# A change to a kernel

A Trainium2 kernel in raw Bass. Each change is traced through the code before it is run; then its result is given, and at the end why.

## The inputs

From the reference program:

~~~python
kernel_name = 'mk_conv_seq_d2_conv_nchw256_7ca1c2'
~~~

The reference program's inputs, by name, type and shape:

~~~text
x: float32 [4, 256, 64, 64]
L0_conv_w1: float32 [16, 256]
L0_conv_b1: float32 [16]
L1_conv_weights: float32 [256, 256, 3, 3]
L1_conv_gamma: float32 [256]
L1_conv_beta: float32 [256]
~~~

## The kernel

This version passes the check below. Parts that the changes do not touch are left out, as marked.

~~~python
from contextlib import ExitStack
import numpy as np
import concourse.bass as bass
from concourse import mybir
F32 = mybir.dt.float32
F32R = mybir.dt.float32r
BF16 = mybir.dt.bfloat16
I16 = mybir.dt.int16
ALU = mybir.AluOpType
ACT = mybir.ActivationFunctionType
AX = mybir.AxisListType
ds = bass.ds
NB, C, H, W = 4, 256, 64, 64
N = H * W
CT = C // 128
KF = 16
SPLIT_A = (1, 1, 2, 2, 1, 3)
SPLIT_B = (1, 2, 1, 2, 3, 1)
KE = KF * len(SPLIT_A)
KS = KE + 3
MT = N // 128
QC = 256
QT = QC // 128
CH = N // QC
GM = 4
G = MT // GM
RP = 4
SC = 512
SCN = QT * N // SC
SL = N // 512
XB = 3
XQ = SL
PROJECT_AT = (2, 4)
WC = 4
DEN = 10.0
EPS = 1e-5
TAPS = 9
PW = W + 2
UR = 16
UN = H // UR
UP = UR // 2
VK = 4
VLEN = VK * CT * UP * PW
PADLEN = CT * (UR + 2) * PW
def items_of(parts):
    out = []
    for g in range(G):
        if "scan" in parts:
            out += [(g, 0, "scan", 0), (g, 0, "scan", 1)]
        if g == 0:
            out += [(g, 4, "back", 0)]
        if g == 1 and "last" not in parts:
            out += [(g, 4, "shift", 0)]
        if "project" in parts and g in PROJECT_AT:
            out += [(g, 4, "project", PROJECT_AT.index(g))]
    steps = [[] for _ in range(G)]
    for n, (g, *item) in enumerate(out):
        steps[g].append((*item, n % 2))
    return steps
def walk(eng, chunk):
    with eng.Fori(0, NB - 1) as b:
# ... lines 62 to 68 left out
        chunk(b, CH - 2, ("scan", "scan_next"))
        chunk(b, CH - 1, ("scan", "scan_next", "border"))
    chunk(NB - 1, 0, ("scan", "fresh"))
    with eng.Fori(1, WC) as j:
        chunk(NB - 1, j, ("scan",))
    chunk(NB - 1, WC, ("scan", "weights"))
    with eng.Fori(WC + 1, CH - 2) as j:
        chunk(NB - 1, j, ("scan",))
    chunk(NB - 1, CH - 2, ("alpha",))
    chunk(NB - 1, CH - 1, ("last",))
def v_view(t):
    return t[:, 0:VLEN].rearrange("p (k c r w) -> p k c r w", k=VK, c=CT, w=PW)
def pad_view(t):
    return t[:, 0:PADLEN // 2].bitcast(BF16).rearrange("p (c r w) -> p c r w", c=CT, w=PW)
def load_x2(sp, x2d, b, to, sems):
    view = x2d.rearrange("(t p n) -> t p n", p=128, n=CT * QC)
    per = CH // UN
    for k in range(UN):
        for c in range(CT):
            t0 = 1 + b * CH + k * per
            sp.dma_start(to[:, c, k * UR * W:(k + 1) * UR * W].rearrange("p (j n) -> p j n", n=QC),
                         view[t0:t0 + per, :, c * QC:(c + 1) * QC].rearrange("j p n -> p j n")
                         ).then_inc(sems[k], 16)
def sign_unit(nc, act, b, u, r, r_in, due, pads, signed, tiles=range(CT)):
    lo, hi = max(u * UR - 1, 0), min((u + 1) * UR + 1, H)
    for k in range(lo // UR, (hi - 1) // UR + 1):
        act.wait_ge(r_in[k], due)
    row = lo - (u * UR - 1)
    for c in tiles:
        nc.scalar.activation(pads[u % 2][:, c, row:row + hi - lo, 1:1 + W],
                             r[:, c, lo * W:hi * W].rearrange("p (h w) -> p h w", w=W),
                             ACT.Sign).then_inc(signed, 1)
def transform_unit(nc, pad, v, v_done):
    d = [pad[:, :, k:k + 2 * UP - 1:2, :] for k in range(4)]
    nc.gpsimd.tensor_tensor(v[:, 0], d[0], d[2], ALU.subtract)
    nc.gpsimd.tensor_tensor(v[:, 1], d[1], d[2], ALU.add)
    nc.gpsimd.tensor_tensor(v[:, 2], d[2], d[1], ALU.subtract)
    nc.gpsimd.tensor_tensor(v[:, 3], d[1], d[3], ALU.subtract).then_inc(v_done, 1)
def attention(nc, x, xt, w1r, cols, ident, wn, wt, x2d, shared):
    xn, An, Bn, fw, tab, wk, x2s, al, sems = shared
    w_in, w_signed, wk_done, al_done, r0_in, pad_zero, signed, v_done, x2_stored = sems
    Fp, f1, f2 = fw[:, 0:512], fw[:, 512:768].bitcast(BF16), fw[:, 768:1024].bitcast(BF16)
    ta, tb = tab[:, 0:512], tab[:, 512:1024]
    pads = [pad_view(fw), pad_view(tab)]
    V = [v_view(An), v_view(Bn)]
    sw = [xn[:, c, TAPS * C:TAPS * C * 3 // 2].bitcast(BF16).rearrange("p (t o) -> p t o", o=C) for c in range(CT)]
    with ExitStack() as ctx:
        def sb(name, shape, dt):
            return ctx.enter_context(nc.sbuf_tensor(name, shape, dt))
        def ps(name, shape, dt=F32):
            return ctx.enter_context(nc.psum_tensor(name, shape, dt))
        def sem(name):
            return ctx.enter_context(nc.semaphore(name))
        xh = sb("xh", [128, MT, C + 2], F32R)
        xl = sb("xl", [128, MT, C], F32R)
        landed = [wk[:, :, :, :, :].rearrange("p c k x o -> p (c k x o)")[
            :, m * 2 * GM * C:(m + 1) * 2 * GM * C].bitcast(F32) for m in range(XB)]
        A = sb("A", [128, N], BF16)
        Bq = sb("Bq", [128, N], BF16)
        P = sb("P", [128, 2, GM * QC], F32)
        Ph = sb("Ph", [128, RP, GM, QC], F32R)
        Pl = sb("Pl", [128, RP, GM, QC], F32R)
        w1s = sb("w1s", [128, CT, 128], F32)
        col = sb("col", [128, 8], F32)
        idf = sb("idf", [128, 128], F32)
        idb = sb("idb", [128, 128], BF16)
        pm = sb("pm", [128, SCN], F32)
        negm = sb("negm", [128, QT], F32)
        ms = sb("ms", [128, 3 * QT], BF16)
        mr = sb("mr", [128, 2, QT], F32)
        mrow = sb("mrow", [3 * QT, 128], BF16)
        rd = sb("rd", [128, QT], F32)
        warm = sb("warm", [128, 1], F32)
        xs = sb("xs", [128, QT, C], F32)
        x2t = sb("x2t", [128, QT, C], F32)
        pe2 = [ps(f"pe2_{k}", [128, GM * QC]) for k in range(2)]
        acc = [ps(f"acc_{i}", [128, 512]) for i in range(QT)]
        misc = [ps(f"misc_{k}", [128, 512]) for k in range(2)]
        banks = misc + acc + [pe2[1]]
        SHIFT0 = 4
        outer_done = sem("outer_done")
        inner_done = sem("inner_done")
        w1_in = sem("w1_in")
        const_in = sem("const_in")
        idb_done = sem("idb_done")
        fill_done = sem("fill_done")
        x_in = [sem(f"x_in{k}") for k in range(XQ)]
        f_filled = sem("f_filled")
        f_copied = sem("f_copied")
        split_step = sem("split_step")
        first_f2 = sem("first_f2")
        warm_done = sem("warm_done")
        ab_done = sem("ab_done")
        border_done = sem("border_done")
        scan_filled = sem("scan_filled")
        scan_reduced = sem("scan_reduced")
        neg_done = sem("neg_done")
        ms_step = sem("ms_step")
        ms_done = sem("ms_done")
        m_filled = sem("m_filled")
        m_copied = sem("m_copied")
        m_stored = sem("m_stored")
        xt_in = [sem(f"xt_in{m}") for m in range(XB)]
        xh_done = sem("xh_done")
        xl_done = sem("xl_done")
        e_done = sem("e_done")
        ph_done = sem("ph_done")
# ... lines 176 to 185 left out
        def _(sp):
            def load_x(at, pieces=range(XQ)):
                batch = x[ds(at, C * N)].rearrange("(t p n) -> p t n", p=128, n=N)
                for k in pieces:
                    sp.dma_start(xn[:, :, k * (N // XQ):(k + 1) * (N // XQ)],
                                 batch[:, :, k * (N // XQ):(k + 1) * (N // XQ)]).then_inc(x_in[k], 16)
            sp.dma_start(w1s[:], w1r.rearrange("(t p) k -> p t k", p=128)).then_inc(w1_in, 16)
            load_x(0, range(1))
            sp.dma_start(col[:], cols).then_inc(const_in, 16)
            sp.dma_start(idf[:], ident).then_inc(const_in, 16)
            load_x(0, range(1, XQ))
            def load_xt(g, at, due):
                if due is not None:
                    sp.wait_ge(xl_done, due)
                sp.dma_start(landed[g % XB], xt[ds(at, GM * 128 * C)].rearrange("(p n) -> p n", p=128)
                             ).then_inc(xt_in[g % XB], 16)
            def store_shift(due, dst):
                sp.wait_ge(m_copied, due)
                sp.dma_start(dst, mrow[:, :]).then_inc(m_stored, 16)
            def store_x2(due, at):
                sp.wait_ge(back_copied, due)
                sp.dma_start(x2d[ds(at, C * QC)].rearrange("(p n) -> p n", p=128),
                             x2s[:, :, :].rearrange("p c n -> p (c n)")).then_inc(x2_stored, 16)
            for g in range(G):
                load_xt(g, g * (GM * 128 * C), g - XB + 1 if g >= XB else None)
            sp.wait_ge(border_done, 2)
            store_shift(1, Bq[KE:KS, 0:QC].rearrange("k (i c) -> k i c", i=QT))
            def ahead(value):
                return value if isinstance(value, int) else sp.snap(value)
            def chunk(b, j, parts):
                t = b * CH + j
                shift_due, back_due, x2_at = ahead(t + 2), ahead(t + 1), ahead(t * (C * QC))
                if "border" in parts:
                    dst = Bn[KE:KS, 0:QC]
                else:
                    dst = Bq[KE:KS, ds(ahead((j + 1) * QC), QC)] if "last" not in parts else None
                if "fresh" in parts:
                    projected_due, x_at = ahead((b + 1) * (2 * SL)), ahead((b + 1) * (C * N))
                if "border" in parts:
                    xt_due = [ahead((b + 1) * G + max(g - XB + 1, 0)) for g in range(G)]
                    xt_at = [ahead((b + 1) * (C * N) + g * (GM * 128 * C)) for g in range(G)]
                store_x2(back_due, x2_at)
                if "last" not in parts:
                    store_shift(shift_due, dst.rearrange("k (i c) -> k i c", i=QT))
                if "fresh" in parts:
                    sp.wait_ge(f_filled, projected_due)
                    if isinstance(b, int):
                        for c in range(CT):
                            sp.dma_start(xn[:, c, 0:TAPS * C], wt[c]).then_inc(w_in, 16)
                    else:
                        load_x(x_at)
                if "border" in parts:
                    for g in range(G):
                        load_xt(g, xt_at[g], xt_due[g])
                if "weights" in parts:
                    sp.wait_ge(w_signed, CT)
                    for c in range(CT):
                        sp.dma_start(xn[:, c, 0:TAPS * C], wn[c]).then_inc(w_in, 16)
                if "alpha" in parts:
                    sp.wait_ge(al_done, CT)
                    sp.wait_ge(wk_done, 1)
                    load_x2(sp, x2d, 0, xn, r0_in)
# ... lines 248 to 250 left out
        def _(pe):
            pe.wait_ge(w1_in, 16)
            held = {k: None for k in range(5)}
            def take(bank):
                if held[bank]:
                    pe.wait_ge(*held[bank])
            def project(s, sl, half, bank):
                take(bank)
                for c in range(CT):
                    mm = pe.matmul(misc[bank][:, 0:256], w1s[:, c, :], xn[:, c, ds(sl * 512 + half * 256, 256)],
                                   start=c == 0, stop=c == CT - 1)
                mm.then_inc(f_filled, 1)
                held[bank] = (f_copied, s * 2 + (half + 1))
            def scan(T, i, q0, bank, a, bq):
                take(bank)
                mc = i // QT
                pe.matmul(banks[bank][:, 0:SC], a[0:KE, ds(q0 + (i % QT) * 128, 128)],
                          bq[0:KE, mc * SC:(mc + 1) * SC], start=True, stop=True).then_inc(scan_filled, 1)
                held[bank] = (scan_reduced, T * SCN + i + 1)
            def shift(T, bank):
                pe.wait_ge(ms_done, T + 1)
                take(bank)
                pe.transpose(banks[bank][0:3 * QT, 0:64].bitcast(BF16), ms[:, :], idb[:, :]).then_inc(m_filled, 1)
                held[bank] = (m_copied, T + 1)
            def back(t, bank):
                pe.wait_ge(evac_done, t * 2 + 2)
                take(bank)
                for c in range(CT):
                    for i in range(QT):
                        mm = pe.transpose(misc[bank][:, c * QC + i * 128:c * QC + (i + 1) * 128],
                                          x2t[:, i, c * 128:(c + 1) * 128], idf[:, :])
                mm.then_inc(back_filled, 1)
                held[bank] = (back_copied, t + 1)
            def energy(g, c0):
                for k in range(GM):
                    m = g * GM + k
                    mm = pe.matmul(pe2[g % 2][:, k * QC:(k + 1) * QC], A[0:KS, m * 128:(m + 1) * 128],
                                   Bq[0:KS, ds(c0, QC)], start=True, stop=True)
                mm.then_inc(e_done, 1)
            def attend(t, g, between):
                for i in range(QT):
                    for k in range(GM):
                        between(i * GM + k)
                        if i == 0 and k == 0:
                            pe.wait_ge(pl_done, t * G + (g + 1))
                        if g == 0 and k == 0:
                            pe.wait_ge(evac_done, t * 2 + (i + 1))
                        m = g * GM + k
                        first, last = g == 0 and k == 0, g == G - 1 and k == GM - 1
                        ph = Ph[:, g % RP, k, i * 128:(i + 1) * 128]
                        pl = Pl[:, g % RP, k, i * 128:(i + 1) * 128]
                        pe.matmul(acc[i][:, 0:C + 2], ph, xh[:, m, :], start=first, stop=False)
                        pe.matmul(acc[i][:, 0:C], ph, xl[:, m, :], start=False, stop=False)
                        mm = pe.matmul(acc[i][:, 0:C + 2], pl, xh[:, m, :], start=False, stop=last)
                        if last and i < QT - 1:
                            mm.then_inc(acc_done, 1)
                        if k == GM - 1 and i == QT - 1:
                            mm.then_inc(av_done, 1)
            pe.wait_ge(fill_done, 1)
            for s in range(SL + 1):
                if s < SL:
                    pe.wait_ge(x_in[s], 16)
                    if s >= 2:
                        pe.wait_ge(f_copied, 2 * (s - 1))
                    for c in range(CT):
                        mm = pe.matmul(pe2[s % 2][:, 0:512], w1s[:, c, :], xn[:, c, s * 512:(s + 1) * 512],
                                       start=c == 0, stop=c == CT - 1)
                    mm.then_inc(f_filled, 2)
                if s > 0:
                    pe.wait_ge(ab_done, 4 * s + 1)
                    for i in range((s - 1) * QT, s * QT):
                        scan(0, i, 0, i % 4, An, Bn)
            for i in range(SCN):
                if i == 2:
                    pe.wait_ge(const_in, 32)
                    pe.wait_ge(idb_done, 1)
                    pe.wait_ge(f_copied, 2 * SL)
                    shift(0, SHIFT0)
                scan(1, i, QC, 2 + i % 2, An, Bn)
                if i == SCN // 2 + 1:
                    pe.wait_ge(border_done, 2)
                    pe.wait_ge(m_stored, 16)
                    energy(0, 0)
            energy(1, 0)
            def chunk(b, j, parts):
                t = b * CH + j
                items = items_of(parts)
                if "last" in parts:
                    held[0], held[1] = (back_copied, t), (m_copied, t + 1)
                else:
                    for k in range(2):
                        held[k] = (scan_reduced, (t + 1) * SCN + (SCN - 1 + k))
                for g in range(G):
                    if "last" not in parts or g < G - 2:
                        pe.wait_ge(ph_done, t * G + (g + 1))
                        if g < G - 2:
                            energy(g + 2, j * QC)
                        else:
                            if g == G - 2:
                                pe.wait_ge(m_stored, (t + 2) * 16)
                            if "border" in parts and g == G - 2:
                                pe.wait_ge(border_done, (b + 2) * 2)
                            energy(g + 2 - G, 0 if "border" in parts else (j + 1) * QC)
                    def between(slot):
                        for at, kind, k, bank in items[g]:
                            if at != slot:
                                continue
                            if kind == "shift":
                                shift(t + 1, bank)
                            elif kind == "back":
                                back(t, bank)
                            elif kind == "project":
                                for q in range(XQ if k == 0 else 0):
                                    pe.wait_ge(x_in[q], (b + 2) * 16)
                                project((b + 1) * SL + (j - 3), j - 3, k, bank)
                            elif "scan_next" in parts:
                                scan(t + 2, 2 * g + k, (j - (CH - 2)) * QC, bank, An, Bn)
                            else:
                                scan(t + 2, 2 * g + k, (j + 2) * QC, bank, A, Bq)
                        if slot == 0 and "fresh" in parts:
                            pe.wait_ge(xl_done, b * G + (g + 1))
                    attend(t, g, between)
            walk(pe, chunk)
            held[0], held[1] = (back_copied, NB * CH), None
            back(NB * CH, 0)
        @block.scalar
        def _(act):
            def exps(q, g):
                act.wait_ge(e_done, q + 1)
                if not (isinstance(q, int) and q < 2):
                    act.wait_ge(pl_done, q - 1)
                nc.scalar.activation(P[:, g % 2, :], pe2[g % 2][:], ACT.Exp)
                if not (isinstance(q, int) and q < 2):
                    act.wait_ge(av_done, q - 1)
                nc.scalar.activation(Ph[:, g % RP, :, :].rearrange("p k n -> p (k n)"), pe2[g % 2][:],
                                     ACT.Exp).then_inc(ph_done, 1)
            def project(s, half, bank):
                n = slice(half * 256, (half + 1) * 256)
                act.wait_ge(f_filled, s * 2 + (half + 1))
                if not (isinstance(s, int) and s == 0):
                    act.wait_ge(ab_done, s * 4 + (2 * half - 1))
                nc.scalar.activation(Fp[0:KS, n], misc[bank][0:KS, 0:256], ACT.Identity, bias=col[0:KS, 0:1])
                nc.scalar.activation(f1[0:KS, n], misc[bank][0:KS, 0:256], ACT.Identity,
                                     bias=col[0:KS, 0:1]).then_inc(f_copied, 1)
            def upper(b, g, used):
                uses = len(range(g % XB, G, XB))
                act.wait_ge(xt_in[g % XB], b * (16 * uses) + (g // XB + 1) * 16)
                if used is not None:
                    act.wait_ge(xs_done, used[0])
                    act.wait_ge(av_done, used[1])
                nc.scalar.copy(xh[:, g * GM:(g + 1) * GM, 0:C],
                               landed[g % XB].rearrange("p (k c) -> p k c", k=GM)).then_inc(xh_done, 1)
            def back(t, bank):
                act.wait_ge(back_filled, t + 1)
                act.wait_ge(x2_stored, t * 16 + 1)
                nc.scalar.copy(x2s[:, :, :].rearrange("p c n -> p (c n)"), misc[bank][:]).then_inc(back_copied, 1)
            act.wait_ge(const_in, 32)
            nc.scalar.activation(warm[:], col[:, 0:1], ACT.Exp).then_inc(warm_done, 1)
            for s in range(SL + 1):
                if s < SL:
                    act.wait_ge(f_filled, 2 * s + 2)
                    if s > 0:
                        act.wait_ge(split_step, 6 * s)
                        act.wait_ge(first_f2, s)
                    bank = pe2[s % 2][0:KS, 0:512]
                    nc.scalar.activation(Fp[0:KS, :], bank, ACT.Identity, bias=col[0:KS, 0:1])
                    nc.scalar.activation(f1[0:KS, :], bank, ACT.Identity, bias=col[0:KS, 0:1]).then_inc(f_copied, 2)
                if s > 0:
                    n = slice((s - 1) * 512, s * 512)
                    act.wait_ge(ab_done, 4 * s + 1)
                    last = nc.scalar.copy(A[0:KS, n], An[0:KS, n])
                    if s == SL:
                        last.then_inc(border_done, 1)
                    last = nc.scalar.copy(Bq[0:KS, n], Bn[0:KS, n])
                    if s == SL:
                        last.then_inc(border_done, 1)
                if s >= 2:
                    upper(0, s - 2, None)
            for k in range(2):
                exps(k, k)
            def chunk(b, j, parts):
                t = b * CH + j
                items = items_of(parts)
                for g in range(G):
                    if "last" not in parts or g < G - 2:
                        exps(t * G + (g + 2), (g + 2) % G)
                    for _, kind, k, bank in items[g]:
                        if kind == "back":
                            back(t, bank)
                        elif kind == "project":
                            project((b + 1) * SL + (j - 3), k, bank)
                    if "border" in parts and g > 0:
                        upper(b + 1, g - 1, (t + 2, t * G + (g + 2)))
                    if "fresh" in parts and g == 0:
                        upper(b, G - 1, (t + 1, t * G + 2))
                    if "weights" in parts and g in (0, 2):
                        act.wait_ge(w_in, 16 * CT)
                        c = g // 2
                        nc.scalar.activation(sw[c].rearrange("p t o -> p (t o)"), xn[:, c, 0:TAPS * C],
                                             ACT.Sign).then_inc(w_signed, 1)
                    if "last" in parts and g < 2 * CT:
                        u, c = divmod(g, CT)
                        act.wait_ge(pad_zero, 2)
                        sign_unit(nc, act, 0, u, xn, r0_in, 32, pads, signed, (c,))
            walk(act, chunk)
            back(NB * CH, 0)
        @block.vector
        def _(dve):
            dve.wait_ge(const_in, 32)
            nc.vector.memset(x2t[:], 0.0).then_inc(evac_done, 2)
            nc.vector.memset(f2[:], 0.0).then_inc(ab_done, 1)
            nc.vector.tensor_copy(idb[:], idf[:]).then_inc(idb_done, 1)
            def split_parts(s, half):
                n = slice(half * 256, (half + 1) * 256)
                dve.wait_ge(f_copied, s * 2 + (half + 1))
                dve.wait_ge(ab_done, s * 4 + (2 * half + 1))
                nc.vector.scalar_tensor_tensor(f2[0:KS, n], f1[0:KS, n], -1.0, Fp[0:KS, n],
                                               ALU.mult, ALU.add).then_inc(split_step, 1)
                nc.vector.scalar_tensor_tensor(ta[0:KS, n], f1[0:KS, n], col[0:KS, 1:2], Fp[0:KS, n],
                                               ALU.mult, ALU.add).then_inc(split_step, 1)
                nc.vector.scalar_tensor_tensor(tb[0:KS, n], f1[0:KS, n], col[0:KS, 3:4], Fp[0:KS, n],
                                               ALU.mult, ALU.add).then_inc(split_step, 1)
            def split_rows(s, sl, half):
                n = slice(half * 256, (half + 1) * 256)
                dve.wait_ge(split_step, s * 6 + (3 * half + 3))
                nc.vector.scalar_tensor_tensor(An[0:KS, ds(sl * 512 + half * 256, 256)], f2[0:KS, n],
                                               col[0:KS, 2:3], ta[0:KS, n], ALU.mult, ALU.add).then_inc(ab_done, 1)
                nc.vector.scalar_tensor_tensor(Bn[0:KS, ds(sl * 512 + half * 256, 256)], f2[0:KS, n],
                                               col[0:KS, 4:5], tb[0:KS, n], ALU.mult, ALU.add).then_inc(ab_done, 1)
            def scan(T, i, bank):
                dve.wait_ge(scan_filled, T * SCN + (i + 1))
                if i == 0 and not (isinstance(T, int) and T == 0):
                    dve.wait_ge(neg_done, T)
                nc.vector.tensor_reduce(pm[:, i:i + 1], banks[bank][:, 0:SC], AX.X, ALU.max).then_inc(scan_reduced, 1)
                if i == SCN - 1:
                    dve.wait_ge(scan_reduced, T * SCN + SCN)
                    dve.wait_ge(ms_done, T)
                    nc.vector.tensor_reduce(negm[:], pm[:].rearrange("p (k i) -> p i k", i=QT), AX.X, ALU.max,
                                            negate=True).then_inc(neg_done, 1)
            def shift(T, bank):
                dve.wait_ge(m_filled, T + 1)
                dve.wait_ge(m_stored, T * 16)
                nc.vector.tensor_copy(mrow[:, :], banks[bank][0:3 * QT, 0:64].bitcast(BF16)).then_inc(m_copied, 1)
            def border(b, t, g):
                half, groups, cols = (G - 2) * GM * 64, (G - 2) * GM * 128, N - QC
                mid = cols // 2
                if g == 1:
                    dve.wait_ge(ab_done, (b + 1) * (4 * SL) + 1)
                    dve.wait_ge(e_done, t * G + 1)
                    nc.vector.tensor_copy(Bq[0:KS, QC:mid], Bn[0:KS, QC:mid])
# ... lines 501 to 510 left out
                if g == 5:
                    dve.wait_ge(e_done, (t + 1) * G)
                    nc.vector.tensor_copy(A[0:KS, groups:N], An[0:KS, groups:N]).then_inc(border_done, 1)
                    nc.vector.tensor_copy(Bq[0:KS, cols:N], Bn[0:KS, cols:N]).then_inc(border_done, 1)
            def lower(q, g):
                dve.wait_ge(ph_done, q + 1)
                nc.vector.tensor_tensor(Pl[:, g % RP, :, :].rearrange("p k n -> p (k n)"), P[:, g % 2, :],
                                        Ph[:, g % RP, :, :].rearrange("p k n -> p (k n)").bitcast(F32),
                                        ALU.subtract).then_inc(pl_done, 1)
            def evacuate(t, i):
                if i < QT - 1:
                    dve.wait_ge(acc_done, t + 1)
                else:
                    dve.wait_ge(av_done, t * G + (G + 2))
                nc.vector.reciprocal(rd[:, i:i + 1], acc[i][:, C:C + 1]).then_inc(rd_done, 1)
                dve.wait_ge(rd_done, t * 2 + (i + 1))
                dve.wait_ge(xs_done, t + 2)
                dve.wait_ge(back_filled, t + 1)
                nc.vector.scalar_tensor_tensor(x2t[:, i, :], acc[i][:, 0:C], rd[:, i:i + 1], xs[:, i, :],
                                               ALU.mult, ALU.add).then_inc(evac_done, 1)
            def make_weights(c, part):
                rows = [sw[c][:, 3 * k:3 * k + 3, :] for k in range(3)]
                if part == 0:
                    dve.wait_ge(w_signed, c + 1)
                    nc.vector.tensor_copy(wk[:, c, 0, :, :], rows[0])
                    nc.vector.tensor_copy(wk[:, c, 3, :, :], rows[2])
                    nc.vector.tensor_tensor(wk[:, c, 1, :, :], rows[0], rows[2], ALU.add).then_inc(outer_done, 1)
                if part == 1:
                    dve.wait_ge(outer_done, c + 1)
                    nc.vector.tensor_tensor(wk[:, c, 2, :, :], wk[:, c, 1, :, :], rows[1],
                                            ALU.subtract).then_inc(inner_done, 1)
                if part == 2:
                    dve.wait_ge(inner_done, c + 1)
                    last = nc.vector.tensor_tensor(wk[:, c, 1, :, :], wk[:, c, 1, :, :], rows[1], ALU.add)
                    if c == CT - 1:
                        last.then_inc(wk_done, 1)
            for s in range(SL):
                dve.wait_ge(f_copied, 2 * s + 2)
                if s > 0:
                    dve.wait_ge(ab_done, 4 * s + 1)
                nc.vector.scalar_tensor_tensor(ta[0:KS, :], f1[0:KS, :], col[0:KS, 1:2], Fp[0:KS, :],
                                               ALU.mult, ALU.add).then_inc(split_step, 3)
                nc.vector.scalar_tensor_tensor(tb[0:KS, :], f1[0:KS, :], col[0:KS, 3:4], Fp[0:KS, :],
                                               ALU.mult, ALU.add).then_inc(split_step, 3)
                dve.wait_ge(first_f2, s + 1)
                dve.wait_ge(split_step, 6 * s + 6)
                n = slice(s * 512, (s + 1) * 512)
                nc.vector.scalar_tensor_tensor(An[0:KS, n], f2[0:KS, :], col[0:KS, 2:3],
                                               ta[0:KS, :], ALU.mult, ALU.add).then_inc(ab_done, 2)
                nc.vector.scalar_tensor_tensor(Bn[0:KS, n], f2[0:KS, :], col[0:KS, 4:5],
                                               tb[0:KS, :], ALU.mult, ALU.add).then_inc(ab_done, 2)
                if s > 0:
                    for i in range((s - 1) * QT, s * QT):
                        scan(0, i, i % 4)
            for i in range((SL - 1) * QT, SL * QT):
                scan(0, i, i % 4)
            for i in range(SCN):
                if i == 2:
                    shift(0, SHIFT0)
                scan(1, i, 2 + i % 2)
            lower(0, 0)
            def chunk(b, j, parts):
                t = b * CH + j
                items = items_of(parts)
                for g in range(G):
                    for _, kind, k, bank in items[g]:
                        if kind == "scan":
                            scan(t + 2, 2 * g + k, bank)
                    if "border" in parts and g == 5:
                        border(b + 1, t, g)
                    if "last" not in parts or g < G - 1:
                        lower(t * G + (g + 1), (g + 1) % G)
                    for _, kind, k, bank in items[g]:
                        if kind == "shift":
                            shift(t + 1, bank)
                    if "border" in parts and g < 5:
                        border(b + 1, t, g)
                    if "project" in parts and g - 1 in PROJECT_AT:
                        split_parts((b + 1) * SL + (j - 3), PROJECT_AT.index(g - 1))
                    if "project" in parts and g - 2 in PROJECT_AT:
                        split_rows((b + 1) * SL + (j - 3), j - 3, PROJECT_AT.index(g - 2))
                    if g == G - 1:
                        for i in range(QT):
                            evacuate(t, i)
                    if "weights" in parts and g >= G - 3 * CT:
                        make_weights(*divmod(g - (G - 3 * CT), 3))
                    if "alpha" in parts and g in (1, 3):
                        dve.wait_ge(w_in, 16 * 2 * CT)
                        c = g // 3
                        nc.vector.tensor_reduce(al[:, c:c + 1], xn[:, c, 0:TAPS * C], AX.X, ALU.add,
                                                apply_absolute_value=True).then_inc(al_done, 1)
            walk(dve, chunk)
        @block.gpsimd
        def _(pool):
            nc.gpsimd.memset(xh[:, :, C:C + 2].bitcast(F32), DEN).then_inc(fill_done, 1)
            pool.wait_ge(fill_done, 1)
            nc.gpsimd.memset(mr[:], 0.0).then_inc(av_done, 2)
            nc.gpsimd.memset(xs[:], 0.0).then_inc(xs_done, 1)
            nc.gpsimd.memset(x2s[:], 0.0).then_inc(x2_stored, 1)
            pool.wait_ge(av_done, 2)
            def parts_of_max(T):
                pool.wait_ge(neg_done, T + 1)
                pool.wait_ge(m_filled, T)
                nc.gpsimd.tensor_tensor(ms[:, 0:QT], negm[:], mr[:, 1, :], ALU.add).then_inc(ms_step, 1)
                pool.wait_ge(ms_step, T * 3 + 1)
                nc.gpsimd.tensor_tensor(mr[:, 0, :], negm[:], ms[:, 0:QT], ALU.subtract).then_inc(ms_step, 1)
                pool.wait_ge(ms_step, T * 3 + 2)
                nc.gpsimd.tensor_tensor(ms[:, QT:2 * QT], mr[:, 0, :], mr[:, 1, :], ALU.add).then_inc(ms_step, 1)
                pool.wait_ge(ms_step, T * 3 + 3)
                nc.gpsimd.tensor_tensor(ms[:, 2 * QT:3 * QT], mr[:, 0, :], ms[:, QT:2 * QT],
                                        ALU.subtract).then_inc(ms_done, 1)
            def lower_x(b, g):
                pool.wait_ge(xh_done, b * G + (g + 1))
                k = slice(g * GM, (g + 1) * GM)
                nc.gpsimd.tensor_tensor(xl[:, k, :], landed[g % XB].rearrange("p (k c) -> p k c", k=GM),
                                        xh[:, k, 0:C].bitcast(F32), ALU.subtract).then_inc(xl_done, 1)
            for s in range(SL):
                pool.wait_ge(f_copied, 2 * s + 2)
                pool.wait_ge(ab_done, 4 * s + 1)
                nc.gpsimd.tensor_tensor(f2[0:KS, :], Fp[0:KS, :], f1[0:KS, :], ALU.subtract).then_inc(first_f2, 1)
                if s >= 3:
                    lower_x(0, s - 3)
            parts_of_max(0)
            for g in range(SL - 3, G - 1):
                lower_x(0, g)
            def chunk(b, j, parts):
                t = b * CH + j
                if "last" not in parts:
                    parts_of_max(t + 1)
                pool.wait_ge(evac_done, t * 2 + 2)
                if "fresh" in parts:
                    pool.wait_ge(xl_done, b * G + 1)
                else:
                    pool.wait_ge(xl_done, (b + 1) * G)
                nc.gpsimd.tensor_tensor(xs[:], xh[:, ds(j * QT, QT), 0:C].bitcast(F32),
                                        xl[:, ds(j * QT, QT), :].bitcast(F32), ALU.add).then_inc(xs_done, 1)
                if "border" in parts:
                    for g in range(G - 1):
                        lower_x(b + 1, g)
                if "fresh" in parts:
                    lower_x(b, G - 1)
                if "alpha" in parts:
                    for k in range(2):
                        nc.gpsimd.memset((fw, tab)[k][:], 0.0).then_inc(pad_zero, 1)
                if "last" in parts:
                    for u in range(2):
                        pool.wait_ge(signed, CT * (u + 1))
                        transform_unit(nc, pads[u], V[u], v_done)
            walk(pool, chunk)
def convolution(nc, gb, x2d, out, shared):
    SLOT = (0, 1, 2, 0)
    LAST = (1, 2, 3, 0)
    PIECE = UR * W
# ... lines 664 to 666 left out
    V = [v_view(An), v_view(Bn)]
# ... lines 668 to 670 left out
    with ExitStack() as ctx:
        def sb(name, shape, dt):
            return ctx.enter_context(nc.sbuf_tensor(name, shape, dt))
        def sem(name):
            return ctx.enter_context(nc.semaphore(name))
        xr = [xn, sb("xr1", [128, CT, N], F32), sb("xr2", [128, CT, N], F32)]
        Y = sb("Y", [128, CT, NB * N], I16)
# ... lines 678 to 686 left out
        pm = [[ctx.enter_context(nc.psum_tensor(f"pm{o}_{k}", [128, UP * W], F32)) for k in range(VK)]
# ... lines 688 to 707 left out
        SM = (lambda k: sm[:, k, :])
        def pieces():
            for b in LAST:
                for c in range(CT):
                    for k in range(UN):
                        yield b, c, k, (xr[SLOT[b]][:, c, k * PIECE:(k + 1) * PIECE] if b else homes[c * UN + k])
        ORDER = (1, 2, 0, 3)
# ... lines 715 to 741 left out
        def _(pool):
            nc.gpsimd.memset(none[:], 0.0).then_inc(none_done, 1)
            pool.wait_ge(none_done, 1)
            def unit(U, u, edges):
                pool.wait_ge(m_filled, (U - 1) * (VK * CT))
                if u == 0:
                    nc.gpsimd.tensor_tensor(pads[0][:, :, 0:1, :], none[:], none[:], ALU.add).then_inc(edge_done, 1)
                    pool.wait_ge(edge_done, edges)
                if u == UN - 1:
                    nc.gpsimd.tensor_tensor(pads[1][:, :, UR + 1:UR + 2, :], none[:], none[:],
                                            ALU.add).then_inc(edge_done, 1)
                    pool.wait_ge(edge_done, edges)
                pool.wait_ge(signed, U * CT + CT)
                transform_unit(nc, pads[u % 2], V[u % 2], v_done)
# ... lines 756 to 760 left out
        @block.scalar
        def _(act):
            for U in range(NB * UN):
                if U + 2 < NB * UN:
                    b, u = divmod(U + 2, UN)
                    act.wait_ge(v_done, U + 1)
                    sign_unit(nc, act, b, u, xr[SLOT[b]], r_in[SLOT[b]], 64 if b == 3 else 32, pads, signed)
                for o in range(CT):
                    n = U * CT + o
                    act.wait_ge(m_filled, VK * n + 1)
                    nc.scalar.copy(m1[:, o, :], pm[o][1][:]).then_inc(m1_done, 1)
            act.wait_ge(root_in, 1)
            nc.scalar.activation(SM(3), SM(2), ACT.Sqrt, bias=eps[:]).then_inc(root_done, 1)
            act.wait_ge(coef_done, 2)
            for b, c, k, r in pieces():
                if b:
                    act.wait_ge(r_in[SLOT[b]][k], 64 if b == 3 else 32)
                else:
                    act.wait_ge(home_in, 16 * len(homes))
                nc.scalar.activation(r, r, ACT.Identity, bias=sm[:, 9, c:c + 1]).then_inc(shift_added, 1)
        @block.tensor
        def _(pe):
# ... lines 783 to 796 left out
        def _(dve):
# ... lines 798 to 801 left out
            def then(ins):
                count[0] += 1
                ins.then_inc(step, 1)
                dve.wait_ge(step, count[0])
# ... lines 806 to 808 left out
            with dve.Fori(0, NB * UN // 2) as h:
                for u in range(2):
                    for o in range(CT):
# ... lines 812 to 815 left out
                        dve.wait_ge(m_filled, h * (2 * CT * VK) + (n * VK + 2))
                        nc.vector.tensor_tensor(plus[:], pm[o][2][:], m1[:, o, :], ALU.add).then_inc(half_done, 1)
                        nc.vector.tensor_tensor(minus[:], m1[:, o, :], pm[o][2][:],
                                                ALU.subtract).then_inc(half_done, 1)
                        dve.wait_ge(half_done, h * (4 * CT) + (2 * n + 2))
                        dve.wait_ge(m_filled, h * (2 * CT * VK) + (n * VK + 3))
# ... lines 822 to 837 left out
            dve.wait_ge(aggregated, CT)
            nc.vector.tensor_tensor(SM(2), SM(1), mv[:, :, 1], ALU.mult).then_inc(root_in, 1)
            dve.wait_ge(root_done, 1)
            then(nc.vector.reciprocal(SM(4), SM(3)))
            then(nc.vector.tensor_tensor(SM(7), SM(5), SM(4), ALU.mult))
            then(nc.vector.tensor_tensor(SM(8), SM(7), mv[:, :, 0], ALU.mult))
            nc.vector.tensor_tensor(SM(9), g2[:, 2:4], SM(8), ALU.subtract).then_inc(coef_done, 2)
            for n, (b, c, k, r) in enumerate(pieces()):
                dve.wait_ge(shift_added, n + 1)
                nc.vector.scalar_tensor_tensor(r, Y[:, c, b * N + k * PIECE:b * N + (k + 1) * PIECE],
                                               sm[:, 7, c:c + 1], r, ALU.mult, ALU.add).then_inc(r_done, 1)
def build(nc, x, xt, w1r, cols, ident, wn, wt, gb, x2d, out):
    with ExitStack() as ctx:
        def sb(name, shape, dt):
            return ctx.enter_context(nc.sbuf_tensor(name, shape, dt))
        def sem(name):
            return ctx.enter_context(nc.semaphore(name))
# ... lines 855 to 868 left out
def kernel(x, L0_conv_w1, L0_conv_b1, L1_conv_weights, L1_conv_gamma, L1_conv_beta):
# ... lines 870 to 893 left out
    args = [nc.dram_tensor(n, a.shape, F32, kind="ExternalInput").ap() for n, a in arrays.items()]
    args.append(nc.dram_tensor("x2", ((NB * CH + 1) * C * QC,), F32, kind="Internal").ap())
    args.append(nc.dram_tensor("out", (NB, C, N), F32, kind="ExternalOutput").ap())
# ... lines 897 to 899 left out
~~~

## The check

Each version is built for the chip and then run in the instruction-level simulator with its race detector on. The run must end, and the outputs must be finite and agree with the reference within bounds. A version can fail by a data race, a semaphore race, a deadlock, NaN or inf, wrong values, a read of memory that it has not written, or a refusal by the build. The simulator fills memory that was never written with NaN and refuses most reads of bytes that still belong to an earlier tile. The race detector takes semaphore waits and drains, with what follows from them, as order. Queue order serves between TensorE's matmuls and transposes, except in the row-tile case below; on another engine it does not order a compute instruction's write after an earlier compute instruction's read, whatever the distance. It also counts as data races, when nothing orders them, two engines on one PSUM bank and 32-partition quadrant, reads included; two matmuls from different row tiles of one tiling mode into one bank and quadrant; and two Pool instructions in which different Q7 cores both read or both write the same 16 partitions, the cores being counted from each operand's start partition. A wait on an engine's compute instruction covers its earlier compute instructions. Most reads of SBUF or PSUM bytes last written under another tensor's name are refused, padding included.

## Change 1, to the kernel above

~~~diff
--- before.py
+++ after.py
@@ -144,6 +144,7 @@
         pe2 = [ps(f"pe2_{k}", [128, GM * QC]) for k in range(2)]
         acc = [ps(f"acc_{i}", [128, 512]) for i in range(QT)]
         misc = [ps(f"misc_{k}", [128, 512]) for k in range(2)]
+        first = [(P[:, m, 0:512], P[:, m, 512:768].bitcast(BF16), P[:, m, 768:1024].bitcast(BF16)) for m in range(2)]
         banks = misc + acc + [pe2[1]]
         SHIFT0 = 4
         outer_done = sem("outer_done")
@@ -157,6 +158,8 @@
         f_copied = sem("f_copied")
         split_step = sem("split_step")
         first_f2 = sem("first_f2")
+        first_tb = sem("first_tb")
+        bias_done = sem("bias_done")
         warm_done = sem("warm_done")
         ab_done = sem("ab_done")
         border_done = sem("border_done")
@@ -206,10 +209,12 @@
                 sp.wait_ge(back_copied, due)
                 sp.dma_start(x2d[ds(at, C * QC)].rearrange("(p n) -> p n", p=128),
                              x2s[:, :, :].rearrange("p c n -> p (c n)")).then_inc(x2_stored, 16)
-            for g in range(G):
-                load_xt(g, g * (GM * 128 * C), g - XB + 1 if g >= XB else None)
+            for g in range(XB):
+                load_xt(g, g * (GM * 128 * C), None)
             sp.wait_ge(border_done, 2)
             store_shift(1, Bq[KE:KS, 0:QC].rearrange("k (i c) -> k i c", i=QT))
+            for g in range(XB, G):
+                load_xt(g, g * (GM * 128 * C), g - XB + 1)
             def ahead(value):
                 return value if isinstance(value, int) else sp.snap(value)
             def chunk(b, j, parts):
@@ -327,11 +332,12 @@
                     pe.wait_ge(f_copied, 2 * SL)
                     shift(0, SHIFT0)
                 scan(1, i, QC, 2 + i % 2, An, Bn)
-                if i == SCN // 2 + 1:
+                if i == SCN // 2:
                     pe.wait_ge(border_done, 2)
                     pe.wait_ge(m_stored, 16)
                     energy(0, 0)
-            energy(1, 0)
+                if i == SCN - 4:
+                    energy(1, 0)
             def chunk(b, j, parts):
                 t = b * CH + j
                 items = items_of(parts)
@@ -406,15 +412,19 @@
                 nc.scalar.copy(x2s[:, :, :].rearrange("p c n -> p (c n)"), misc[bank][:]).then_inc(back_copied, 1)
             act.wait_ge(const_in, 32)
             nc.scalar.activation(warm[:], col[:, 0:1], ACT.Exp).then_inc(warm_done, 1)
+            act.wait_ge(bias_done, 1)
             for s in range(SL + 1):
                 if s < SL:
                     act.wait_ge(f_filled, 2 * s + 2)
-                    if s > 0:
-                        act.wait_ge(split_step, 6 * s)
-                        act.wait_ge(first_f2, s)
+                    if s >= 2:
+                        act.wait_ge(split_step, 6 * (s - 1))
+                        act.wait_ge(first_tb, s - 1)
                     bank = pe2[s % 2][0:KS, 0:512]
-                    nc.scalar.activation(Fp[0:KS, :], bank, ACT.Identity, bias=col[0:KS, 0:1])
-                    nc.scalar.activation(f1[0:KS, :], bank, ACT.Identity, bias=col[0:KS, 0:1]).then_inc(f_copied, 2)
+                    F, F1, Fm = (t[0:KS, :] for t in first[s % 2])
+                    nc.scalar.activation(F, bank, ACT.Identity, bias=col[0:KS, 0:1])
+                    nc.scalar.activation(F1, bank, ACT.Identity, bias=col[0:KS, 0:1])
+                    nc.scalar.activation(Fm, bank, ACT.Identity, scale=col[0:KS, 3:4],
+                                         bias=col[0:KS, 5:6]).then_inc(f_copied, 2)
                 if s > 0:
                     n = slice((s - 1) * 512, s * 512)
                     act.wait_ge(ab_done, 4 * s + 1)
@@ -424,10 +434,10 @@
                     last = nc.scalar.copy(Bq[0:KS, n], Bn[0:KS, n])
                     if s == SL:
                         last.then_inc(border_done, 1)
-                if s >= 2:
-                    upper(0, s - 2, None)
-            for k in range(2):
-                exps(k, k)
+            for g in range(G - 1):
+                upper(0, g, None)
+                if g in (2, 4):
+                    exps(g // 2 - 1, g // 2 - 1)
             def chunk(b, j, parts):
                 t = b * CH + j
                 items = items_of(parts)
@@ -459,6 +469,7 @@
             dve.wait_ge(const_in, 32)
             nc.vector.memset(x2t[:], 0.0).then_inc(evac_done, 2)
             nc.vector.memset(f2[:], 0.0).then_inc(ab_done, 1)
+            nc.vector.tensor_tensor(col[:, 5:6], col[:, 0:1], col[:, 3:4], ALU.mult).then_inc(bias_done, 1)
             nc.vector.tensor_copy(idb[:], idf[:]).then_inc(idb_done, 1)
             def split_parts(s, half):
                 n = slice(half * 256, (half + 1) * 256)
@@ -548,27 +559,28 @@
                 dve.wait_ge(f_copied, 2 * s + 2)
                 if s > 0:
                     dve.wait_ge(ab_done, 4 * s + 1)
-                nc.vector.scalar_tensor_tensor(ta[0:KS, :], f1[0:KS, :], col[0:KS, 1:2], Fp[0:KS, :],
-                                               ALU.mult, ALU.add).then_inc(split_step, 3)
-                nc.vector.scalar_tensor_tensor(tb[0:KS, :], f1[0:KS, :], col[0:KS, 3:4], Fp[0:KS, :],
-                                               ALU.mult, ALU.add).then_inc(split_step, 3)
+                F, F1, _ = first[s % 2]
+                nc.vector.scalar_tensor_tensor(ta[0:KS, :], F1[0:KS, :], col[0:KS, 1:2], F[0:KS, :],
+                                               ALU.mult, ALU.add).then_inc(split_step, 6)
+                if s > 0:
+                    for i in range((s - 1) * QT, s * QT):
+                        scan(0, i, i % 4)
+                dve.wait_ge(split_step, 6 * s + 6)
                 dve.wait_ge(first_f2, s + 1)
-                dve.wait_ge(split_step, 6 * s + 6)
                 n = slice(s * 512, (s + 1) * 512)
                 nc.vector.scalar_tensor_tensor(An[0:KS, n], f2[0:KS, :], col[0:KS, 2:3],
                                                ta[0:KS, :], ALU.mult, ALU.add).then_inc(ab_done, 2)
+                dve.wait_ge(first_tb, s + 1)
                 nc.vector.scalar_tensor_tensor(Bn[0:KS, n], f2[0:KS, :], col[0:KS, 4:5],
                                                tb[0:KS, :], ALU.mult, ALU.add).then_inc(ab_done, 2)
-                if s > 0:
-                    for i in range((s - 1) * QT, s * QT):
-                        scan(0, i, i % 4)
             for i in range((SL - 1) * QT, SL * QT):
                 scan(0, i, i % 4)
             for i in range(SCN):
                 if i == 2:
                     shift(0, SHIFT0)
                 scan(1, i, 2 + i % 2)
-            lower(0, 0)
+                if i == SCN - 3:
+                    lower(0, 0)
             def chunk(b, j, parts):
                 t = b * CH + j
                 items = items_of(parts)
@@ -627,11 +639,11 @@
             for s in range(SL):
                 pool.wait_ge(f_copied, 2 * s + 2)
                 pool.wait_ge(ab_done, 4 * s + 1)
-                nc.gpsimd.tensor_tensor(f2[0:KS, :], Fp[0:KS, :], f1[0:KS, :], ALU.subtract).then_inc(first_f2, 1)
-                if s >= 3:
-                    lower_x(0, s - 3)
+                F, F1, Fm = (t[0:KS, :] for t in first[s % 2])
+                nc.gpsimd.tensor_tensor(f2[0:KS, :], F, F1, ALU.subtract).then_inc(first_f2, 1)
+                nc.gpsimd.tensor_tensor(tb[0:KS, :], F, Fm, ALU.add).then_inc(first_tb, 1)
             parts_of_max(0)
-            for g in range(SL - 3, G - 1):
+            for g in range(G - 1):
                 lower_x(0, g)
             def chunk(b, j, parts):
                 t = b * CH + j
~~~

### Trace

1. Hunks in order.
- `first`: views of `P` per slot m: F fp32 0:512, F1 bf16 in 512:768, Fm bf16 in 768:1024.
- New semaphores `first_tb`, `bias_done`.
- SP: xt loads 0..2, then the first `store_shift`, then loads 3..7.
- PE: `energy(0, 0)` at i=8 (was 9), `energy(1, 0)` at i=12 (was after the loop).
- ACT prologue: waits `bias_done`; writes F, F1, Fm to `first[s % 2]` with looser waits; `upper` moves behind the s loop, `exps(0,0)` after g=2, `exps(1,1)` after g=4.
- DVE: writes `col[:, 5:6]`; `ta` now adds 6 to `split_step`; `tb` is removed; scans move ahead of the rows; `lower(0, 0)` moves to i=13.
- Pool: writes `f2` and `tb`; all `lower_x(0, ·)` follow `parts_of_max(0)`.

2. Constants: KE=96, KS=99, SL=8, SCN=16, G=8, XB=3. `P[:, m, 512:768].bitcast(BF16)` has 512 elements, as F does. All views carry the name `P`, so a later read under `P` keeps its name. SBUF does not grow. `attend` assigns its own local `first`, which leaves the outer one alone.

3. `col[:, 5:6]`: DVE waits `const_in` 32, both constant DMAs complete, and then multiplies columns 0 and 3. ACT waits `bias_done` 1 before reading column 5. The printed attention code otherwise reads columns 0 to 4 only. Scale and bias as [P,1] operands are legal for ACTIVATE; the Trainium skill's ScalarE page gives both as per-partition pointers.

4. Does Fm keep the values? Old `tb` = f1·col3 + F. New `tb` = F + bf16(col3·bank + col0·col3). With col3 equal to 0 or -1 the rounding commutes and the result is identical. The split needs exactly such selectors: F, less f1, less f2. The array itself sits in left-out lines of `kernel`, so this rests on the structure. Pool adds fp32 and bf16 inputs into fp32, as its `f2` subtraction already mixed them.

5. May ACT overwrite `first[0]` at s=2 too early? It waits `split_step` 6, which DVE's `ta` of s=0 gives, and `first_tb` 1, which Pool's `tb` of s=0 gives. Pool's `f2` comes earlier in that queue and the wait covers it. At s=7 the waits are 36 and 6, the readers of s=5. Slots 0 and 1 have no earlier readers at s=0 and 1, so every reuse has its wait.

6. PSUM in the prologue: `f_copied` is now attached to the Fm activation, the last of three reads. PE at s≥2 waits `f_copied` 2(s-1), which is the completion for s-2, before writing `pe2[s % 2]`.

7. `f2` and `tb` on Pool at s wait `ab_done` 4s+1. At s=0 that is the memset's 1; at s=1 it is 5, after both row instructions of s=0 have read `f2` and `tb`. DVE waits `first_f2` s+1 before An and `first_tb` s+1 before Bn, and `split_step` 6s+6 for `ta`. The total after s=7 is 48, so the later `s * 6` waits keep their base. Both Pool instructions start at partition 0, so each Q7 core keeps its own partitions.

8. Is there a cycle from the moved scans? At s DVE writes `ta`, then scans pieces of s-1. PE issues the matmuls of s before those scans and needs `ab_done` 4s+1, already given by s-1. Pool's `f2` of s needs no scan of s-1. PE's `take` reaches back four scans. No cycle.

9. `exps(0, 0)` writes all of `P[:, 0]`, and `exps(1, 1)` all of `P[:, 1]`. ACT at s=8 waited `ab_done` 33. The Bn write giving the last 2 followed DVE's waits on `first_tb` 8 and `split_step` 48, so readers of s=6 and s=7 are done.

10. SP order: loads 0..2 need nothing. `store_shift` needs `m_copied` 1: DVE at T=1 i=2, from PE's transpose, from Pool's `ms_done` 1, from `neg_done` 1. Pool reaches `parts_of_max(0)` without any `lower_x`. Loads 3..7 then need `xl_done` 1..5. ACT's `upper(0,3)` needs load 3, after Pool's `lower_x(0,0)`. `exps(1,1)` after `upper(0,4)` needs `e_done` 2 only. That chain runs forward.

11. PE at i=8 waits `border_done` 2 and `m_stored` 16. `energy(0,0)` writes `pe2[0]`; its last ACT read is covered by `f_copied` 16 at i=2. `energy(1,0)` at i=12 writes `pe2[1]`, which held the shift transpose in bank 4. `m_stored` 16 follows `m_copied` 1, so DVE's read has finished.

12. DVE at i=13 blocks on `ph_done` 1: `exps(0,0)`, after `upper(0,0..2)` and `e_done` 1 from i=8. None of these needs scans 14 or 15. PE may fill 14 and 15, since `take` needs scans 12 and 13, which DVE reduced before `lower`. No deadlock.

13. Moving `lower` removes an ordering: did `pl_done` 1 protect the acc banks? Scans 14 and 15 of T=1 use banks 2 and 3, `acc[0]` and `acc[1]`. In chunk 0 `attend` writes `acc[0]` after `pl_done` 1 and `evac_done`, and DVE may not yet have reduced 14 and 15. `evac_done` starts at 2 from a memset, so it does not help. But `chunk` sets `held[0]` to `scan_reduced` 31 and `held[1]` to 32. `items_of` places two scans at slot 0 of g=0 with banks 0 and 1, and `between(0)` runs before the first acc matmul. `take(1)` waits `scan_reduced` 32, the last T=1 reduction. The head of `walk` for batch 0 is left out; the visible last batch starts with "scan" at j=0, so the same holds there. The race is closed by that `take`.

14. Other users of the moved order: `exps(2)` waits `pl_done` 1 for `P[:, 0]`, which `lower(0,0)` itself gives. `negm` for T=1 still waits `ms_done` 1. `split_parts` on DVE rewrites `f2` and `tb` after DVE's own waits on Pool. ACT's later `project` writes `Fp` and `f1`, which the prologue no longer touches. `xh` and `xl` writers keep their `xh_done`/`xl_done` counts: 7 before the chunks, the eighth in "fresh".

15. Weighing: no fault was found on any traced schedule. The riskiest access is the first attention matmul into `acc[0]` and `acc[1]` against the late scans 14 and 15; the `take` on `held[1] = (scan_reduced, 32)` closes it. Residual doubt is the unseen `cols` values and the head of `walk`. The forecast is a pass.

Verdict before the run: it passes the check (chance of passing: 86 in 100).

### Result

The version passed the check.

## Why change 1 passed

A near version deadlocked:

~~~text
DeadlockException: Deadlock detected!
simulate(): machine quiescent with 55 timeline(s) still parked — deadlock:
  core 0 I-4744: parked on SemWait { wait: SyncWait { sync_type: semaphore, id: 148, ant_name: Some("e_done"), wait_mode: sem_ge_imm, wait_value: Some(1), wait_reg: None }, receive_overhead_ns: 8 }
  core 0 I-507: parked on SemWait { wait: SyncWait { sync_type: semaphore, id: 142, ant_name: Some("m_stored"), wait_mode: sem_ge_imm, wait_value: Some(16), wait_reg: None }, receive_overhead_ns: 29 }
[cut]
~~~

From that version to this one:

~~~diff
--- before.py
+++ after.py
@@ -210,8 +210,10 @@
                 sp.dma_start(x2d[ds(at, C * QC)].rearrange("(p n) -> p n", p=128),
                              x2s[:, :, :].rearrange("p c n -> p (c n)")).then_inc(x2_stored, 16)
-            for g in range(G):
-                load_xt(g, g * (GM * 128 * C), g - XB + 1 if g >= XB else None)
+            for g in range(XB):
+                load_xt(g, g * (GM * 128 * C), None)
             sp.wait_ge(border_done, 2)
             store_shift(1, Bq[KE:KS, 0:QC].rearrange("k (i c) -> k i c", i=QT))
+            for g in range(XB, G):
+                load_xt(g, g * (GM * 128 * C), g - XB + 1)
             def ahead(value):
                 return value if isinstance(value, int) else sp.snap(value)
~~~

The place that could most easily have broken is the SP queue in the prologue. ACT now runs `upper(0, g, None)` for g=0, 1, 2 and then `exps(0, 0)`, whose first wait is `e_done` 1. PE gives that from `energy(0, 0)`, behind `pe.wait_ge(m_stored, 16)`, and SP's `store_shift(1, ...)` gives that 16.

In the near version all eight `load_xt` calls stand before that store. Load g waits `xl_done` g-2 from g=3 on. Pool's `lower_x(0, g)` needs `xh_done` g+1, and ACT has given only 3 when it reaches `exps(0, 0)`, so `xl_done` stops at 3. Load 6 needs 4, so SP never reaches the store. The message prints waits on `e_done` 1 (I-4744, likely ACT) and `m_stored` 16 (I-507, likely PE). The `xl_done` and `xh_done` waits are not in the printed part; the code supplies them.

The passing version issues only `for g in range(XB)` first, without waits, then the store, then loads 3 to 7. The store depends on `border_done` and `m_copied` 1, neither of which needs a later load.

The deciding rule comes from the code: SP's waits block everything behind them. In the kernel before change 1, `upper` ran inside the s loop and the prologue's `exps` followed g=0 to 6, so `xl_done` 5 needed no `e_done`.

On a chip. No chip run of this version is shown, and a pass in the simulator leaves that open.

The trace in hindsight. Step 10 decided it: it walked `store_shift` back through `m_copied`, the transpose, `ms_done` and `neg_done`, saw that no `lower_x` stands in that chain, and then let the loads follow. It did not spell out the cycle that the old order would give, and step 15 named the acc banks as the riskiest place instead. Step 13's `take` on `scan_reduced` 32 recounts correctly.

Step 4 rested on a guess about `cols`, which is filled in left-out lines; step 13 took the head of `walk` from its visible last batch. The pass settles both doubts for the simulator's check with these inputs.

To carry over. When activations that wait on PE are moved between a queue's load consumers, trace whether the DMA queue must issue later loads, whose waits need those consumers, before it issues the store PE waits for.
